# Query-rope pipeline of the attention phase: order of the three engines on the rope bank, a separate high-part buffer, and re-timed rope steps in the pair schedule

A Trainium2 kernel in raw Bass, reviewed for correctness before it was run.

## The reference

~~~python
import numpy as np
import jax
import jax.numpy as jnp
def _softmax(x, axis=-1):
    return jax.nn.softmax(x, axis=axis)
def _gelu(x):
    return jax.nn.gelu(x, approximate=True)
def _silu(x):
    return jax.nn.silu(x)
def _sigmoid(x):
    return jax.nn.sigmoid(x)
def _layernorm(x, axis=-1, eps=1e-05):
    m = jnp.mean(x, axis=axis, keepdims=True)
    v = jnp.var(x, axis=axis, keepdims=True)
    return (x - m) / jnp.sqrt(v + eps)
def _scatter_add(tgt, idx, src, axis=0):
    return tgt.at[idx].add(src)
def _segment_sum(src, seg, n):
    return jax.ops.segment_sum(src, seg, n)
kernel_name = 'mk_decoder_preln_d1_seqx_r4_b51232'
def setup_inputs(seed: int=0):
    np.random.seed(seed)
    _w = jnp.asarray
    def _rec_inputs():
        import jax
        import jax.numpy as jnp
        _rk = jax.random.key(seed)
        x = -0.000125 + 0.9999 * jax.random.normal(jax.random.fold_in(_rk, 1), (4, 512, 512), jnp.float32)
        _lenS = 512 - jax.random.randint(jax.random.fold_in(_rk, 7), (4,), 0, max(1, 512 // 4) + 1, jnp.int32)
        _lenS2 = 512 - jax.random.randint(jax.random.fold_in(_rk, 8), (4,), 0, max(1, 512 // 4) + 1, jnp.int32)
        fside_BxS2xS2_0 = -3.05549e-07 + 0.0199987 * jax.random.normal(jax.random.fold_in(_rk, 11), (4, 512, 512), jnp.float32)
        _ctx_1024P = jax.random.normal(jax.random.fold_in(_rk, 12), (4, 16, 256), jnp.float32)
        _ctx_1024c = jax.random.dirichlet(jax.random.fold_in(_rk, 512), 0.3 * jnp.ones((16,), jnp.float32), (4, 512))
        _ctx_1024t = jnp.einsum('bsk,bkd->bsd', _ctx_1024c, _ctx_1024P)
        _ctx_1024t = _ctx_1024t * jax.lax.rsqrt(jnp.mean(jnp.square(_ctx_1024t)) + 1e-12) * 0.953939
        ctx_1024 = 6.82029e-06 + 0.0200006 * (_ctx_1024t + 0.3 * jax.random.normal(jax.random.fold_in(_rk, 612), (4, 512, 256), jnp.float32))
        return (x, fside_BxS2xS2_0, ctx_1024)
    x, fside_BxS2xS2_0, ctx_1024 = _rec_inputs()
    def _L0_attn_setup():
        import jax, jax.numpy as jnp
        import numpy as np
        import math
        H = 16
        DN = 128
        DR = 64
        DV = 128
        Q_LORA = 384
        KV_LORA = 128
        EPS = 1e-06
        ROPE_BASE = 10000.0
        YARN_FACTOR = 16.0
        ORIG_MAX = 2048
        def rmsnorm(x, w):
            return x * jax.lax.rsqrt(jnp.mean(x * x, axis=-1, keepdims=True) + EPS) * w
        def rotate_half(x):
            h = x.shape[-1] // 2
            return jnp.concatenate([-x[..., h:], x[..., :h]], axis=-1)
        def yarn_cos_sin(L, dtype):
            pos2 = jnp.arange(0, DR, 2, dtype=jnp.float32)
            inv_freq = 1.0 / ROPE_BASE ** (pos2 / DR)
            wavelen = 2.0 * jnp.pi / inv_freq
            ramp = jnp.clip((ORIG_MAX / wavelen - 1.0) / (4.0 - 1.0), 0.0, 1.0)
            inv_freq = inv_freq * (1.0 - ramp) + inv_freq / YARN_FACTOR * ramp
            t = jnp.arange(L, dtype=jnp.float32)
            freqs = jnp.outer(t, inv_freq)
            emb = jnp.concatenate([freqs, freqs], axis=-1)
            attn_factor = 0.1 * math.log(YARN_FACTOR) + 1.0
            cos = (jnp.cos(emb) * attn_factor)[None, :, None, :].astype(dtype)
            sin = (jnp.sin(emb) * attn_factor)[None, :, None, :].astype(dtype)
            return (cos, sin)
        key = jax.random.key(seed)
        ks = jax.random.split(key, 8)
        s = 0.02
        hid = 512
        return {'x': jax.random.normal(ks[0], (2, 512, hid), jnp.float32), 'w_qa': jax.random.normal(ks[1], (hid, Q_LORA), jnp.float32) * s, 'q_norm_w': jnp.ones((Q_LORA,), jnp.float32), 'w_qb': jax.random.normal(ks[2], (Q_LORA, H * (DN + DR)), jnp.float32) * s, 'w_kva': jax.random.normal(ks[3], (hid, KV_LORA + DR), jnp.float32) * s, 'kv_norm_w': jnp.ones((KV_LORA,), jnp.float32), 'w_kvb': jax.random.normal(ks[4], (KV_LORA, H * (DN + DV)), jnp.float32) * s, 'w_o': jax.random.normal(ks[5], (H * DV, hid), jnp.float32) * s}
    _L0_attn_all = _L0_attn_setup()
    _L0_attn_in = {k: v for k, v in _L0_attn_all.items() if k in ('w_qa', 'q_norm_w', 'w_qb', 'w_kva', 'kv_norm_w', 'w_kvb', 'w_o')}
    del _L0_attn_all
    def _L0_xattn_setup():
        import jax, jax.numpy as jnp
        import numpy as np
        EPS = 1e-06
        QMAX = 127.0
        def _smooth_quant_linear(x, w):
            amax_x = jnp.max(jnp.abs(x), axis=0)
            amax_w = jnp.max(jnp.abs(w), axis=0)
            s = jnp.sqrt(jnp.maximum(amax_x, EPS) / jnp.maximum(amax_w, EPS))
            s = jnp.maximum(s, EPS)
            xs = x / s
            ws = w * s
            x_scale = jnp.maximum(jnp.max(jnp.abs(xs), axis=-1, keepdims=True), EPS) / QMAX
            w_scale = jnp.maximum(jnp.max(jnp.abs(ws), axis=-1, keepdims=True), EPS) / QMAX
            x_q = jnp.clip(jnp.round(xs / x_scale), -QMAX, QMAX)
            w_q = jnp.clip(jnp.round(ws / w_scale), -QMAX, QMAX)
            return x_q @ w_q.T * x_scale * w_scale.T
        def _expert_forward(xe, guw, dw):
            h = _smooth_quant_linear(xe, guw)
            gate, up = jnp.split(h, 2, axis=-1)
            a = jax.nn.silu(gate) * up
            return _smooth_quant_linear(a, dw)
        key = jax.random.key(seed)
        k1, k2, k3 = jax.random.split(key, 3)
        E, T, D, I = (8, 512, 512, 256)
        x = jax.random.normal(k1, (E, T, D), dtype=jnp.float32)
        gate_up_weight = jax.random.normal(k2, (E, 2 * I, D), dtype=jnp.float32) * 0.02
        down_weight = jax.random.normal(k3, (E, D, I), dtype=jnp.float32) * 0.02
        return {'x': x, 'gate_up_weight': gate_up_weight, 'down_weight': down_weight}
    _L0_xattn_all = _L0_xattn_setup()
    _L0_xattn_in = {k: v for k, v in _L0_xattn_all.items() if k in ()}
    del _L0_xattn_all
    def _L0_ffn_setup():
        import jax, jax.numpy as jnp
        import numpy as np
        B, S, D, E, FF, TOPK = (4, 512, 512, 8, 128, 2)
        key = jax.random.key(seed)
        k0, k1, k2, k3, k4 = jax.random.split(key, 5)
        x = jax.random.normal(k0, (B, S, D), dtype=jnp.float32)
        router_w = jax.random.normal(k1, (E, D), dtype=jnp.float32) * 0.02
        w1 = jax.random.normal(k2, (E, D, FF), dtype=jnp.float32) * 0.02
        w2 = jax.random.normal(k3, (E, FF, D), dtype=jnp.float32) * 0.02
        w3 = jax.random.normal(k4, (E, D, FF), dtype=jnp.float32) * 0.02
        return {'x': x, 'router_w': router_w, 'w1': w1, 'w2': w2, 'w3': w3}
    _L0_ffn_all = _L0_ffn_setup()
    _L0_ffn_in = {k: v for k, v in _L0_ffn_all.items() if k in ('router_w', 'w1', 'w2', 'w3')}
    del _L0_ffn_all
    return {'x': x, 'fside_BxS2xS2_0': fside_BxS2xS2_0, 'ctx_1024': ctx_1024, 'L0_attn_w_qa': _L0_attn_in['w_qa'], 'L0_attn_q_norm_w': _L0_attn_in['q_norm_w'], 'L0_attn_w_qb': _L0_attn_in['w_qb'], 'L0_attn_w_kva': _L0_attn_in['w_kva'], 'L0_attn_kv_norm_w': _L0_attn_in['kv_norm_w'], 'L0_attn_w_kvb': _L0_attn_in['w_kvb'], 'L0_attn_w_o': _L0_attn_in['w_o'], 'L0_ffn_router_w': _L0_ffn_in['router_w'], 'L0_ffn_w1': _L0_ffn_in['w1'], 'L0_ffn_w2': _L0_ffn_in['w2'], 'L0_ffn_w3': _L0_ffn_in['w3']}
def reference(x, fside_BxS2xS2_0, ctx_1024, L0_attn_w_qa, L0_attn_q_norm_w, L0_attn_w_qb, L0_attn_w_kva, L0_attn_kv_norm_w, L0_attn_w_kvb, L0_attn_w_o, L0_ffn_router_w, L0_ffn_w1, L0_ffn_w2, L0_ffn_w3):
    import jax
    import jax.numpy as jnp
    def _L0_attn_ref(x, w_qa, q_norm_w, w_qb, w_kva, kv_norm_w, w_kvb, w_o):
        import jax, jax.numpy as jnp
        import numpy as np
        import math
        H = 16
        DN = 128
        DR = 64
        DV = 128
        Q_LORA = 384
        KV_LORA = 128
        EPS = 1e-06
        ROPE_BASE = 10000.0
        YARN_FACTOR = 16.0
        ORIG_MAX = 2048
        def rmsnorm(x, w):
            return x * jax.lax.rsqrt(jnp.mean(x * x, axis=-1, keepdims=True) + EPS) * w
        def rotate_half(x):
            h = x.shape[-1] // 2
            return jnp.concatenate([-x[..., h:], x[..., :h]], axis=-1)
        def yarn_cos_sin(L, dtype):
            pos2 = jnp.arange(0, DR, 2, dtype=jnp.float32)
            inv_freq = 1.0 / ROPE_BASE ** (pos2 / DR)
            wavelen = 2.0 * jnp.pi / inv_freq
            ramp = jnp.clip((ORIG_MAX / wavelen - 1.0) / (4.0 - 1.0), 0.0, 1.0)
            inv_freq = inv_freq * (1.0 - ramp) + inv_freq / YARN_FACTOR * ramp
            t = jnp.arange(L, dtype=jnp.float32)
            freqs = jnp.outer(t, inv_freq)
            emb = jnp.concatenate([freqs, freqs], axis=-1)
            attn_factor = 0.1 * math.log(YARN_FACTOR) + 1.0
            cos = (jnp.cos(emb) * attn_factor)[None, :, None, :].astype(dtype)
            sin = (jnp.sin(emb) * attn_factor)[None, :, None, :].astype(dtype)
            return (cos, sin)
        B, L, _ = x.shape
        q = rmsnorm(x @ w_qa, q_norm_w) @ w_qb
        q = q.reshape(B, L, H, DN + DR)
        q_nope, q_rope = (q[..., :DN], q[..., DN:])
        kv = x @ w_kva
        kv_c, k_rope = (kv[..., :KV_LORA], kv[..., KV_LORA:])
        kv = rmsnorm(kv_c, kv_norm_w) @ w_kvb
        kv = kv.reshape(B, L, H, DN + DV)
        k_nope, v = (kv[..., :DN], kv[..., DN:])
        k_rope = jnp.broadcast_to(k_rope[:, :, None, :], (B, L, H, DR))
        cos, sin = yarn_cos_sin(L, x.dtype)
        q_rope = q_rope * cos + rotate_half(q_rope) * sin
        k_rope = k_rope * cos + rotate_half(k_rope) * sin
        q = jnp.concatenate([q_nope, q_rope], axis=-1)
        k = jnp.concatenate([k_nope, k_rope], axis=-1)
        scale = 1.0 / math.sqrt(DN + DR)
        scores = jnp.einsum('blhd,bmhd->bhlm', q, k) * scale
        mask = jnp.tril(jnp.ones((L, L), bool))
        scores = jnp.where(mask[None, None], scores, jnp.array(-1e+30, scores.dtype))
        attn = jax.nn.softmax(scores, axis=-1)
        out = jnp.einsum('bhlm,bmhd->blhd', attn, v)
        return out.reshape(B, L, H * DV) @ w_o
    def _L0_xattn_ref(x, gate_up_weight, down_weight):
        import jax, jax.numpy as jnp
        import numpy as np
        EPS = 1e-06
        QMAX = 127.0
        def _smooth_quant_linear(x, w):
            amax_x = jnp.max(jnp.abs(x), axis=0)
            amax_w = jnp.max(jnp.abs(w), axis=0)
            s = jnp.sqrt(jnp.maximum(amax_x, EPS) / jnp.maximum(amax_w, EPS))
            s = jnp.maximum(s, EPS)
            xs = x / s
            ws = w * s
            x_scale = jnp.maximum(jnp.max(jnp.abs(xs), axis=-1, keepdims=True), EPS) / QMAX
            w_scale = jnp.maximum(jnp.max(jnp.abs(ws), axis=-1, keepdims=True), EPS) / QMAX
            x_q = jnp.clip(jnp.round(xs / x_scale), -QMAX, QMAX)
            w_q = jnp.clip(jnp.round(ws / w_scale), -QMAX, QMAX)
            return x_q @ w_q.T * x_scale * w_scale.T
        def _expert_forward(xe, guw, dw):
            h = _smooth_quant_linear(xe, guw)
            gate, up = jnp.split(h, 2, axis=-1)
            a = jax.nn.silu(gate) * up
            return _smooth_quant_linear(a, dw)
        return jax.vmap(_expert_forward)(x, gate_up_weight, down_weight)
    def _L0_ffn_ref(x, router_w, w1, w2, w3):
        import jax, jax.numpy as jnp
        import numpy as np
        B, S, D, E, FF, TOPK = (4, 512, 512, 8, 128, 2)
        bsz, seq, dim = x.shape
        num_experts = router_w.shape[0]
        x_flat = x.reshape(-1, dim)
        expert_scores = x_flat @ router_w.T
        top_scores, selected = jax.lax.top_k(expert_scores, TOPK)
        top_scores = jax.nn.softmax(top_scores.astype(jnp.float32), axis=-1).astype(x.dtype)
        flat_expert_idx = selected.reshape(-1)
        num_tokens_per_expert = jnp.bincount(flat_expert_idx, length=num_experts)
        sorted_indices = jnp.argsort(flat_expert_idx, stable=True)
        scatter_indices = sorted_indices // TOPK
        x_gathered = x_flat[scatter_indices]
        scores_sorted = top_scores.reshape(-1)[sorted_indices]
        xb = x_gathered.astype(jnp.bfloat16)
        gs = num_tokens_per_expert.astype(jnp.int32)
        w1b = w1.astype(jnp.bfloat16)
        w2b = w2.astype(jnp.bfloat16)
        w3b = w3.astype(jnp.bfloat16)
        x1 = jax.lax.ragged_dot(xb, w1b, gs)
        x3 = jax.lax.ragged_dot(xb, w3b, gs)
        h = jax.nn.silu(x1) * x3
        routed = jax.lax.ragged_dot(h, w2b, gs).astype(x.dtype)
        weighted = routed * scores_sorted[:, None]
        out_flat = jnp.zeros_like(x_flat).at[scatter_indices].add(weighted)
        return out_flat.reshape(bsz, seq, dim)
    x = x + _L0_attn_ref(_layernorm(x, axis=-1), L0_attn_w_qa, L0_attn_q_norm_w, L0_attn_w_qb, L0_attn_w_kva, L0_attn_kv_norm_w, L0_attn_w_kvb, L0_attn_w_o)
    x = x + _L0_xattn_ref(_layernorm(x, axis=-1), fside_BxS2xS2_0, ctx_1024)
    x = x + _L0_ffn_ref(_layernorm(x, axis=-1), L0_ffn_router_w, L0_ffn_w1, L0_ffn_w2, L0_ffn_w3)
    return x
_drawn_inputs = setup_inputs
def setup_inputs(seed=0):
    import zlib
    import numpy as np
    out = dict(_drawn_inputs(seed))
    spreads = {'L0_attn_q_norm_w': (1.0, 0.6), 'L0_attn_kv_norm_w': (1.0, 0.6)}
    factors = {'L0_attn_w_qa': 8.0,
     'L0_attn_w_qb': 8.0,
     'L0_ffn_router_w': 3.733,
     'L0_ffn_w1': 3.288,
     'L0_ffn_w2': 3.208,
     'L0_ffn_w3': 3.214}
    for name, (base, spread) in spreads.items():
        noise = np.random.default_rng([zlib.crc32(name.encode()), seed]).standard_normal(out[name].shape)
        drawn = base * np.exp(spread * noise) if base else spread * noise
        out[name] = jnp.asarray(drawn.astype(out[name].dtype))
    for name, factor in factors.items():
        out[name] = (out[name] * factor).astype(out[name].dtype)
    return out
~~~

## The kernel before

This version failed with a data race:

~~~text
PsumBankConflict: PSUM bank conflict (core 0): Activation READ(bank6) and the earlier DVE READ(bank6) both use PSUM bank 6, partitions 32-63, and nothing orders them: the earlier instruction is DVE instruction #238 and engine Activation is only synchronized with DVE instructions through #237. Two engines may not access one 2048-byte PSUM bank within the same 32-partition quadrant at the same time, reads included and whether or not their bytes overlap (here partitions 0-127 on DVE and 32-63 on Activation): the bank is one single-ported RAM per partition and the hardware does not arbitrate. On trn2 the NEFF runs to completion and NRT reports TRAINIUM_NC_ERROR_TYPE_PSUM_COLLISION (NRT_EXEC_COMPLETED_WITH_ERR, code 1004), a colliding read can return corrupted data and a colliding Activation or DVE write is mostly dropped; measured for every pairing of a PE write, an Activation read or write and a DVE read or write in one block, clean across quadrants and across banks. Order the two with a semaphore wait, or put them on different banks. (neuron-cc's scheduler fences such pairs, in a pass concourse does not run; Tile serializes the accesses to each PSUM bank.)
Prior Instruction I-4301 : DVE TensorTensor wait:S[r_mm]>=1 out=[dt.float32@arena_set+32768:[[52400, 128], [1, 512]]] in=[dt.float32@bank6_set:[[512, 128], [1, 512]], dt.float32@arena_set+20224:[[52400, 128], [1, 512]]] op=AluOpType.mult  update:S[r_rot]++1
[cut]
~~~

Parts that the change does not touch are left out, as marked.

~~~python
import concourse.bass as bass
from concourse import mybir
from contextlib import ExitStack
import math
B, L, D = 4, 512, 512
P = 128
TB = L // P
NT = B * TB
DC = D // P
H, DN, DR, DV = 16, 128, 64, 128
QL, KVL = 384, 128
QC = QL // P
AW = QL + KVL + DR
NPAIR = B * H // 2
GH = 8
E, FF = 8, 128
INNER = 256
PSCALE = 4096.0
ROUND = 12582912.0
QMAX = 127.0
def decoder_layer(nc, x, fside, ctxw, w_qa, q_norm_w, w_qb, w_kva, kv_norm_w, w_kvb, w_o,
                  router_w, w1, w2, w3, rope_tab, out):
    fp32, fp16, bf16, u32 = mybir.dt.float32, mybir.dt.float16, mybir.dt.bfloat16, mybir.dt.uint32
    ALU, ACT, AX = mybir.AluOpType, mybir.ActivationFunctionType, mybir.AxisListType
    RMAX = bass.bass_isa.ReduceOp.max
    es = ExitStack()
    def sem(name):
        return es.enter_context(nc.semaphore(name))
    def at(t, off, n):
        return t[:, off:off + n] if isinstance(off, int) else t[:, bass.ds(off, n)]
    x1_dram = nc.dram_tensor("x_after_attention", (B, L, D), fp32, kind="Internal").ap()
    with es:
        ident16 = es.enter_context(nc.sbuf_tensor("ident16", [P, P], fp16))
        identb = es.enter_context(nc.sbuf_tensor("identb", [P, P], bf16))
        identf = es.enter_context(nc.sbuf_tensor("identf", [P, P], fp32))
        maskb = es.enter_context(nc.sbuf_tensor("maskb", [P, P], bf16))
        scal = es.enter_context(nc.sbuf_tensor("scal", [P, 40], fp32))
        banks = [es.enter_context(nc.psum_tensor(f"bank{i}", [P, 512], fp32)) for i in range(8)]
# ... lines 39 to 52 left out
        ARENA = 52400
        arena = es.enter_context(nc.sbuf_tensor("arena", [P, ARENA], fp32))
# ... lines 55 to 61 left out
        WA = take(2 * DC * AW, fp16)
        WQ = take(2 * QC * H * DN, fp16)
        WR = take(2 * QC * H * DR, fp16)
        early_free = place[0]
        WO = take(2 * H * D, fp16)
        ROPE = take(2 * TB * DR)
        COST, SINT = take(L), take(L)
        fixed = place[0]
        OT = take(2 * 2 * GH * L, fp16)
        CT_N, CN_N, KR_N = 2 * (QC + 1) * L, 2 * TB * KVL, 3 * L
        ODD_AT = 2 * place[0]
        take(CT_N + CN_N + KR_N, fp16)
        RT1 = take(L)
        PF = take(10 * P)
        PH = take(20 * P, fp16)
        XA_AT = place[0]
        XA = take(TB * D)
        RSW = take(L)
        PT = take(2 * 2 * TB * L, fp16)
        prepared = place[0]
        EVEN_AT = 2 * place[0]
        take(CT_N + CN_N + KR_N, fp16)
        arena16 = arena[:, :].bitcast(fp16)
        XT = take(D)
        QN = take(2 * 2 * L, fp16)
        QR_AT = place[0]
        QR = take(2 * 3 * L, fp16)
        ROPEF = arena[:, QR_AT:QR_AT + 2 * TB * 2 * DR]
        XN = take(D)
        XH = take(2 * D, fp16)
        XNT = take(2 * D, fp16)
        CF = take(QL + KVL)
        CH = take(2 * (QL + KVL), fp16)
        KF = take(2 * DR)
        KN = take(3 * P, fp16)
# ... lines 97 to 103 left out
        carry = small[:, 19:20]
        square_out = take(QL + KVL, fp16)
        SO = arena[:, early_free:early_free + H * D]
        place[0] = fixed
        SB = take(QC * H * (DN + DR))
        SK = take(H * (DN + DV))
        HB = take(2 * 2 * QC * DN, fp16)
        HK = take(2 * 2 * 2 * P, fp16)
        assert place[0] <= XA_AT
        place[0] = XA_AT + TB * D
        SA = take(DC * AW)
        HO = take(2 * 2 * D, fp16)
        HBT = take(2 * 2 * QC * P, fp16)
        HKT = take(2 * 2 * 2 * P, fp16)
# ... lines 118 to 130 left out
        xt_in, ln_stat, ln_agg, ln_var, ln_rstd, xn_made, xn_hi, xn_lo = (
            sem(n) for n in ("xt_in", "ln_stat", "ln_agg", "ln_var", "ln_rstd", "xn_made", "xn_hi", "xn_lo"))
        xn_t, xn_te, qa_mm, kv_mm, sq_done, sv_made, srq_made = (
            sem(n) for n in ("xn_t", "xn_te", "qa_mm", "kv_mm", "sq_done", "sv_made", "srq_made"))
        cf_made, ch_hi, ch_lo, kr_own, kr_made, cn_made, ct_t, kr_t, ct_te, kr_te = (
            sem(n) for n in ("cf_made", "ch_hi", "ch_lo", "kr_own", "kr_made", "cn_made", "ct_t", "kr_t", "ct_te", "kr_te"))
        srq_pow = sem("srq_pow")
        s_mm, s_max, s_bias, s_exp, s_rc, s_hi, s_lo = (
            sem(n) for n in ("s_mm", "s_max", "s_bias", "s_exp", "s_rc", "s_hi", "s_lo"))
        pt_in = [sem(f"pt_in{k}") for k in range(TB)]
        s_r4 = sem("s_r4")
        pv_mm, o_hi, o_lo, qn_mm, qn_hi, qn_lo = (sem(n) for n in ("pv_mm", "o_hi", "o_lo", "qn_mm", "qn_hi", "qn_lo"))
        r_mm, r_swap, r_rot, r_sin, r_sum, r_hi, r_split = (
            sem(n) for n in ("r_mm", "r_swap", "r_rot", "r_sin", "r_sum", "r_hi", "r_split"))
        tab_t, tab_made = sem("tab_t"), sem("tab_made")
        y_mm, y_added, xa_in, xa_out = sem("y_mm"), sem("y_added"), sem("xa_in"), sem("xa_out")
        TRI = ((0, 0), (0, 1), (1, 0))
        S_BANKS, T_BANK, O_BANK, Y_BANK, Q_BANK, R_BANK, P_BANK = (0, 1, 2), 2, 3, 4, 5, 6, 7
        bank16 = [b_[:, :].bitcast(fp16) for b_ in banks]
        bankb = [b_[:, :].bitcast(bf16) for b_ in banks]
        def place_of(par):
            if isinstance(par, int):
                return ODD_AT if par else EVEN_AT
            return ((par + 1) & 1) * (EVEN_AT - ODD_AT) + ODD_AT
        def rows_of(par, first, n, rows, tile):
            v = at(arena16, place_of(par) + first, n).rearrange("p (a q) -> p a q", a=rows)
            return v[:, :, tile * P:(tile + 1) * P] if isinstance(tile, int) else v[:, :, bass.ds(tile * P, P)]
        def part_ct(par, tile):
            return rows_of(par, 0, CT_N, 2 * (QC + 1), tile)
        def part_cn(par, tile):
            return rows_of(par, CT_N, CN_N, 2, tile)
        def part_kr(par, tile):
            return rows_of(par, CT_N + CN_N, KR_N, 3, tile)
        def ct(par, hl, chunk, tok, n):
            return at(arena16, place_of(par) + ((hl * 4 + chunk) * L + tok), n)
        def cn(par, hl, tile):
            return at(arena16, place_of(par) + (CT_N + (hl * TB + tile) * P), P)
        def kr(par, kind, tok, n):
            return at(arena16, place_of(par) + (CT_N + CN_N + kind * L + tok), n)
        def wq(hl, chunk, head):
            return at(WQ, (hl * QC + chunk) * H * DN + head * DN, DN)
# ... lines 172 to 177 left out
        def qn(h, hl, tok, n):
            return QN[:, (h * 2 + hl) * L + tok:(h * 2 + hl) * L + tok + n]
        def qr(par, kind, tok, n):
            return QR[:, (par * 3 + kind) * L + tok:(par * 3 + kind) * L + tok + n]
        def pt(hp, hl, kt, q, n):
            o = ((hp * TB + kt) * 2 + hl) * L + q
# ... lines 184 to 198 left out
        PROJECT = {(0, 6): (4, range(0, 4)), (1, 0): (5, range(4, 6)), (1, 2): (5, range(6, 8)),
                   (1, 5): (4, range(0, 1)), (1, 6): (4, range(1, 5)), (0, 0): (5, range(5, 8))}
        ADD = {(1, 3): 5, (0, 1): 5}
        def started(q):
            return not (isinstance(q, int) and q < 0)
        XALL_AT = XA_AT - (B - 1) * TB * D
        XALL = arena[:, XALL_AT:XALL_AT + NT * D]
        place[0] = 0
        WF = [take(TB * D) for _ in range(2)]
        WC = [take(TB * INNER) for _ in range(2)]
# ... lines 209 to 213 left out
        NX = [take(TB * D) for _ in range(2)]
        HF = [take(TB * D) for _ in range(2)]
        WSB = [take(D) for _ in range(1)]
# ... lines 217 to 219 left out
        SG = [take(TB * INNER) for _ in range(2)]
        AG = [take(TB * INNER) for _ in range(2)]
        QX = [take(TB * D, bf16) for _ in range(2)]
        QXT = [take(DC * L, bf16) for _ in range(2)]
        QWT = [take(DC * L, bf16) for _ in range(2)]
        DIAG = [take(2 * D) for _ in range(2)]
        WSB.append(take(D))
        RWN = take(D)
        RT = take(DC * E)
        sm = [take(100) for _ in range(2)]
        AMT = [t[:, 0:32] for t in sm]
        AM = [t[:, 32:40] for t in sm]
        SS, RS = [t[:, 40:44] for t in sm], [t[:, 44:48] for t in sm]
        XM, WM = [t[:, 48:52] for t in sm], [t[:, 52:56] for t in sm]
        IV = [t[:, 56:60] for t in sm]
# ... lines 235 to 238 left out
        MXT = take(D)
        XT32, XTB = take(D), take(D, bf16)
        MSG = take(E * FF)
        MH = take(E * FF, bf16)
        MHT = take(E * FF, bf16)
# ... lines 244 to 246 left out
        IX = ms[:, 64:72].bitcast(u32)
# ... lines 248 to 266 left out
        LIN = ((D, 0), (INNER, 1))
# ... lines 268 to 306 left out
        def later_pool(pool):
# ... lines 308 to 313 left out
            def scaled(r, l, u):
                wid = LIN[l][0]
                W = WF[u] if l == 0 else WC[u]
# ... lines 317 to 321 left out
            with pool.Fori(0, B // 2) as r:
# ... lines 323 to 339 left out
                X = at(XALL, batch_of(r, 0) * TB * D, TB * D)
# ... lines 341 to 360 left out
        def later_act(act):
            act.preload_act_table_set("silu_and_others")
            act.wait_ge(y_added, NPAIR)
            act.wait_ge(w1_in, DC * 16)
            act.activation(W1B, W1S, ACT.Copy).then_inc(w_cast, 1)
            act.wait_ge(w3_in, DC * 16)
            act.activation(W3B, W3S, ACT.Copy).then_inc(w_cast, 1)
            def rounded(r, l, u, kind):
                wid, li = LIN[l][0], layer_of(r, l, u)
# ... lines 370 to 374 left out
                for t in range(TB):
                    act.wait_ge(made, li * TB + t + 1)
                    act.activation(QX[u][:, t * D:t * D + wid], rows[:, t * stride:t * stride + wid], ACT.Copy,
                                   bias=-ROUND).then_inc(done, 1)
            def transposed(r, l, u, kind):
# ... lines 380 to 382 left out
                for t in range(TB):
                    act.wait_ge(tr, li * TB + t + 1)
                    act.activation(dst[u].rearrange("p (c q) -> p c q", c=DC)[:, 0:c, t * P:(t + 1) * P],
                                   bankb[4 * u + t % 2][:, 0:wid].rearrange("p (c q) -> p c q", c=c),
                                   ACT.Copy).then_inc(te, 1)
            def output_scales(r, l, u):
                act.wait_ge(w_row, layer_of(r, l, u) + 1)
                act.activation(WSB[u], banks[4 * u + 2][:, :], ACT.Copy).then_inc(wsb_made, 1)
            def silu(r, u):
                for t in range(TB):
# ... lines 393 to 395 left out
            with act.Fori(0, B // 2) as r:
                for l in range(2):
                    for u in range(2):
                        wid, li = LIN[l][0], layer_of(r, l, u)
                        act.wait_ge(v_bc, li * 2 + 2)
                        act.activation(WSB[u][:, 0:wid], banks[4 * u + 3][:, 0:wid], ACT.Copy).then_inc(s_row, 1)
                    rounded(r, l, 0, 0)
                    rounded(r, l, 1, 0)
# ... lines 404 to 415 left out
            act.wait_ge(w2_in, 16)
            act.activation(W2B, W1S, ACT.Copy).then_inc(w_cast, 1)
            def front(n):
                act.wait_ge(m_t, n + 1)
                act.activation(XTB, banks[0][:, :], ACT.Copy).then_inc(m_tb, 1)
                act.activation(XT32, banks[0][:, :], ACT.Copy).then_inc(m_t32, 1)
            def silus(n):
                act.wait_ge(m_x, 2 * n + 1)
# ... lines 424 to 426 left out
            def evac(n):
                act.wait_ge(m_ht, n + 1)
                act.activation(MHT, bankb[6], ACT.Copy).then_inc(m_hte, 1)
            front(0)
            silus(0)
# ... lines 432 to 439 left out
        def later_dve(dve):
# ... lines 441 to 448 left out
            def norm_batch(r, u):
                s = r * 2 + u
                X = at(XALL, batch_of(r, u) * TB * D, TB * D)
# ... lines 452 to 463 left out
                for t in range(TB):
                    dve.tensor_scalar(NX[u][:, t * D:(t + 1) * D], xall(batch_of(r, u) * TB + t),
                                      qmv[:, 2 * t:2 * t + 1], qrs[:, t:t + 1], ALU.subtract, ALU.mult)\
                        .then_inc(q_norm, 1)
            def scales(r, l, u):
# ... lines 469 to 526 left out
            def outputs(r, l, u):
# ... lines 528 to 535 left out
                if l == 1 and u == 1:
                    dve.wait_ge(l_out, li * TB + TB)
                    X = at(XALL, batch_of(r, u) * TB * D, TB * D)
# ... lines 539 to 570 left out
            def apply(n):
                dve.wait_ge(m_rstd, n + 1)
                if not (isinstance(n, int) and n == 0):
                    dve.wait_ge(m_t, n)
                dve.tensor_scalar(MXT, xall(n), mmv[:, 0:1], mrs, ALU.subtract, ALU.mult).then_inc(m_norm, 1)
            def norm(n):
                stats(n)
                apply(n)
            def route(n):
# ... lines 580 to 583 left out
                link(dve.max(MX, SCO))
                dve.tensor_tensor(DZ, MX[:, 1:2], MX[:, 0:1], ALU.subtract).then_inc(m_dz, 1)
                link(dve.max_index(IX, MX, SCO))
                link(dve.tensor_copy(IXF, IX))
# ... lines 588 to 815 left out
        def _(pool):
# ... lines 817 to 827 left out
            pool.affine_select(out=maskb[:, :], in_=maskb[:, :], compare_op=ALU.is_ge, fill=-1e30, base=0,
                               pattern=[[-1, P]], channel_multiplier=1).then_inc(const_made, 1)
            def prep_rstd(n):
                pool.wait_ge(ln_var, n + 1)
                pool.tensor_tensor(rstd, veps, half[:, 0:1], ALU.pow).then_inc(ln_rstd, 1)
            def prep_norm(n):
                pool.wait_ge(sv_made, n + 1)
                pool.tensor_tensor(srq, sv, half[:, 0:2], ALU.pow).then_inc(srq_pow, 1)
            def bias(G, g):
                pool.wait_ge(s_max, G + 1)
                k = g & 3
                pool.tensor_tensor(NB[:, k:k + 1], NEGM[:, k:k + 1], sc_exp, ALU.mult).then_inc(s_bias, 1)
            def rope_sum(i):
                pool.wait_ge(r_swap, i + 1)
                pool.tensor_tensor(RSW, RSW, SINT, ALU.mult).then_inc(r_sin, 1)
                pool.wait_ge(r_rot, i + 1)
                pool.wait_ge(r_sin, i + 1)
                pool.tensor_tensor(RT1, RT1, RSW, ALU.add).then_inc(r_sum, 1)
            def rope_split(i, par):
                pool.wait_ge(r_hi, i + 1)
                for h in range(2):
                    a, o = h * DR, (par * 3 + h) * L
                    last = pool.tensor_tensor(QR[a:a + DR, (par * 3 + 2) * L:(par * 3 + 3) * L], RT1[a:a + DR, :],
                                              QR[a:a + DR, o:o + L], ALU.subtract)
                last.then_inc(r_split, 1)
            def pair(i, j, first=False, last=False, prep=None):
                for g in range(8):
                    bias(8 * i + g, g)
                    if not last:
                        if g == 4:
                            rope_sum(i + 1)
                        if g == 6:
                            rope_split(i + 1, 1 - j)
                    if prep is not None and j == 0:
                        if g == 0:
                            prep_rstd(prep[0])
                        if g == 3:
                            prep_norm(prep[0])
            prep_rstd(0)
            pool.wait_ge(amax_done, 1)
            pool.partition_all_reduce(amx[:, 0:3], amax[:, 0:3], P, RMAX).then_inc(amax_all, 1)
            for n in range(TB):
                if n + 1 < TB:
                    prep_rstd(n + 1)
                prep_norm(n)
            pool.wait_ge(amax_done, 2)
            pool.partition_all_reduce(amx[:, 3:5], amax[:, 3:5], P, RMAX).then_inc(amax_all, 1)
            pool.wait_ge(tab_made, 2)
            rope_sum(0)
            rope_split(0, 0)
            walk(pair)
            later_pool(pool)
        @block.scalar
        def _(act):
            act.preload_act_table_set("exp_and_others")
            def split_head(h, hp):
                if not (isinstance(h, int) and h < 2):
                    act.wait_ge(hw_t, 2 * h - 2)
                B3 = SB.rearrange("p (c h n) -> p c h n", c=QC, h=H)
                src = B3[:, :, h:h + 1, :] if isinstance(h, int) else B3[:, :, bass.ds(h, 1), :]
                src = src.rearrange("p c a n -> p c (a n)")
                act.activation(HB[:, hp * 768:hp * 768 + 384].rearrange("p (c n) -> p c n", c=QC),
                               src[:, :, 0:DN], ACT.Copy, scale=ainv[:, 3:4])
                R3 = WR[:, 0:QC * H * DR].rearrange("p (c n) -> p c n", c=QC)
                dst = R3[:, :, h * DR:(h + 1) * DR] if isinstance(h, int) else R3[:, :, bass.ds(h * DR, DR)]
                act.activation(dst, src[:, :, DN:DN + DR], ACT.Copy, scale=ainv[:, 3:4])
                for kv in range(2):
                    last = act.activation(HK[:, hp * 512 + kv * 256:hp * 512 + kv * 256 + P],
                                          at(SK, h * 256 + kv * P, P), ACT.Copy, scale=ainv[:, 1 + kv:2 + kv])
                last.then_inc(hw_hi, 1)
            def split_out(h, hp):
                if not (isinstance(h, int) and h < 2):
                    act.wait_ge(hw_o, h - 1)
                act.activation(HO[:, hp * 1024:hp * 1024 + D], at(SO, h * D, D), ACT.Copy,
                               scale=ainv[:, 4:5]).then_inc(ho_hi, 1)
            def transposed(h, hp):
                act.wait_ge(hw_t, 2 * h + 2)
                act.activation(HKT[:, hp * 512:(hp + 1) * 512], bank16[1 + 4 * hp][:, 0:512], ACT.Copy).then_inc(hw_tek, 1)
            def head_products(h, hp):
                act.wait_ge(hw_q, h + 1)
                q3 = WQ[:, 0:QC * H * DN].rearrange("p (c n) -> p c n", c=QC)
                act.activation(q3[:, :, bass.ds(h * DN, DN)], banks[2 + 4 * hp][:, 0:384].rearrange("p (c n) -> p c n", c=QC),
                               ACT.Copy).then_inc(hw_qh, 1)
                act.wait_ge(hw_o, h + 1)
                act.activation(wo(0, h), banks[3 + 4 * hp][:, :], ACT.Copy).then_inc(hw_oh, 1)
            def all_heads():
                act.wait_ge(units, 2)
# ... lines 915 to 929 left out
            def prep_hi(n):
                act.wait_ge(xn_made, n + 1)
                if not (isinstance(n, int) and n == 0):
                    act.wait_ge(xn_t, n)
                act.activation(XH[:, 0:D], XN, ACT.Copy).then_inc(xn_hi, 1)
            def prep_te(n, bank=P_BANK):
                act.wait_ge(xn_t, n + 1)
                act.activation(XNT, bank16[bank][:, :], ACT.Copy).then_inc(xn_te, 1)
            def prep_squares(n):
                act.wait_ge(qa_mm, n + 1)
# ... lines 940 to 943 left out
            def prep_scale(n):
                act.wait_ge(srq_made, n + 1)
                if not (isinstance(n, int) and n == 0):
                    act.wait_ge(ch_lo, n)
                act.activation(CF[:, 0:QL], banks[P_BANK][:, 0:QL], ACT.Copy, scale=srq[:, 0:1])
                act.activation(CF[:, QL:QL + KVL], banks[Y_BANK][:, 0:KVL], ACT.Copy,
                               scale=srq[:, 1:2]).then_inc(cf_made, 1)
            def prep_cn(n, par, tile):
                act.wait_ge(ch_lo, n + 1)
                act.activation(part_cn(par, tile), CH.rearrange("p (l c) -> p l c", l=2)[:, :, QL:QL + KVL],
                               ACT.Copy).then_inc(cn_made, 1)
            def exps(G, g):
                k = g & 3
# ... lines 957 to 962 left out
            def out_hi(Hd, gpar, slot):
                act.wait_ge(pv_mm, Hd + 1)
                act.activation(ot(gpar, 0, slot, 0, L), banks[O_BANK][:, :], ACT.Copy).then_inc(o_hi, 1)
            def qn_hi_(Hd, h):
                act.wait_ge(qn_mm, Hd + 1)
                act.activation(qn(h, 0, 0, L), banks[Q_BANK][:, :], ACT.Copy).then_inc(qn_hi, 1)
            def rope_swap(i):
                act.wait_ge(r_mm, i + 1)
                if i > 0:
                    act.wait_ge(r_sum, i)
                for a in range(0, P, 64):
                    for o in (0, 32):
                        last = act.activation(RSW[a + o:a + o + 32, :], banks[R_BANK][a + 32 - o:a + 64 - o, :], ACT.Copy)
                last.then_inc(r_swap, 1)
            def rope_hi(i, par):
                act.wait_ge(r_sum, i + 1)
                for h in range(2):
                    o = (par * 3 + h) * L
                    for a in range(0, P, DR):
                        last = act.activation(QR[a:a + DR, o:o + L], RT1[h * DR:(h + 1) * DR, :], ACT.Copy)
                last.then_inc(r_hi, 1)
            def pair(i, j, first=False, last=False, prep=None):
                G = 8 * i
                for g in range(8):
                    if g == 5 and not first:
                        Hd = 2 * i - 1
                        out_hi(Hd, (Hd >> 3) & 1, Hd & 7)
                    if g == 0 and not first:
                        Hd = 2 * i - 2
                        out_hi(Hd, (Hd >> 3) & 1, Hd & 7)
                    if g == 2:
                        qn_hi_(2 * i + 1, 1)
                    if g == 6 and not last:
                        qn_hi_(2 * i + 2, 0)
                    exps(G + g, g)
                    if prep is not None and (j, g) == (0, 4):
                        prep_scale(prep[0])
                    if prep is not None and j == 0:
                        if g == 0:
                            prep_hi(prep[0])
                        if g == 1:
                            prep_te(prep[0])
                        if g == 3:
                            prep_squares(prep[0])
                        if g == 7:
                            prep_cn(*prep)
                    if g == 3 and not last:
                        rope_swap(i + 1)
                    if g == 5 and not last:
                        rope_hi(i + 1, 1 - j)
            prep_hi(0)
            act.wait_ge(units, 1)
            act.activation(WA[:, 0:DC * AW], SA, ACT.Copy, scale=ainv[:, 0:1]).then_inc(wa_hi, 1)
            prep_te(0, T_BANK)
            act.wait_ge(tab_t, 1)
            act.activation(COST, banks[0][:, :], ACT.Copy).then_inc(tab_made, 1)
            act.activation(SINT, banks[1][:, :], ACT.Copy).then_inc(tab_made, 1)
            for n in range(TB):
                if n + 1 < TB:
                    prep_hi(n + 1)
                prep_squares(n)
                if n + 1 < TB:
# ... lines 1025 to 1027 left out
                if n < QC:
                    act.wait_ge(wb_in, 16)
                    act.wait_ge(nw_in, 32)
                    w = SB[:, n * 3072:(n + 1) * 3072]
                    act.activation(w, w, ACT.Copy, scale=qnw[:, n:n + 1]).then_inc(normed, 1)
            all_heads()
            rope_swap(0)
            rope_hi(0, 0)
            qn_hi_(0, 0)
            walk(pair)
# ... lines 1038 to 1041 left out
        def _(dve):
# ... lines 1043 to 1047 left out
            def units_of_latents():
# ... lines 1049 to 1059 left out
                dve.scalar_tensor_tensor(out=WA[:, DC * AW:2 * DC * AW], in0=SA, scalar=ainv[:, 0:1],
                                         in1=WA[:, 0:DC * AW], op0=ALU.mult, op1=ALU.subtract).then_inc(wa_lo, 1)
            def units_of_heads():
                dve.wait_ge(amax_all, 2)
# ... lines 1064 to 1067 left out
            def split_head(h, hp):
# ... lines 1069 to 1073 left out
                dve.scalar_tensor_tensor(out=b2[:, 1], in0=src[:, :, 0:DN], scalar=ainv[:, 3:4],
                                         in1=b2[:, 0], op0=ALU.mult, op1=ALU.subtract)
                def r3(hl):
                    w = WR[:, hl * QC * H * DR:(hl + 1) * QC * H * DR].rearrange("p (c n) -> p c n", c=QC)
                    return w[:, :, h * DR:(h + 1) * DR] if isinstance(h, int) else w[:, :, bass.ds(h * DR, DR)]
                dve.scalar_tensor_tensor(out=r3(1), in0=src[:, :, DN:DN + DR], scalar=ainv[:, 3:4],
                                         in1=r3(0), op0=ALU.mult, op1=ALU.subtract)
                for kv in range(2):
                    o = hp * 512 + kv * 256
                    last = dve.scalar_tensor_tensor(out=HK[:, o + P:o + 2 * P], in0=at(SK, h * 256 + kv * P, P),
                                             scalar=ainv[:, 1 + kv:2 + kv], in1=HK[:, o:o + P],
                                                    op0=ALU.mult, op1=ALU.subtract)
                last.then_inc(hw_lo, 1)
            def split_out(h, hp):
                dve.wait_ge(ho_hi, h + 1)
                o = hp * 1024
                dve.scalar_tensor_tensor(out=HO[:, o + D:o + 2 * D], in0=at(SO, h * D, D), scalar=ainv[:, 4:5],
                                         in1=HO[:, o:o + D], op0=ALU.mult, op1=ALU.subtract).then_inc(ho_lo, 1)
            def transposed(h, hp):
                dve.wait_ge(hw_t, 2 * h + 1)
                dve.tensor_copy(HBT[:, hp * 768:(hp + 1) * 768], bank16[4 * hp][:, 0:768]).then_inc(hw_teb, 1)
            def head_products(h, hp):
# ... lines 1096 to 1098 left out
                dve.tensor_tensor(q3l[:, :, bass.ds(h * DN, DN)], banks[2 + 4 * hp][:, 0:384].rearrange("p (c n) -> p c n", c=QC),
                                  q3[:, :, bass.ds(h * DN, DN)], ALU.subtract).then_inc(hw_ql, 1)
                dve.wait_ge(hw_oh, h + 1)
                dve.tensor_tensor(wo(1, h), banks[3 + 4 * hp][:, :], wo(0, h), ALU.subtract).then_inc(hw_ol, 1)
            def all_heads():
                units_of_heads()
# ... lines 1105 to 1132 left out
            def prep_xn(n):
                dve.wait_ge(ln_rstd, n + 1)
                src = XA[:, n * D:(n + 1) * D] if isinstance(n, int) and n < TB else XT
                dve.tensor_scalar(XN, src, mv[:, 0:1], rstd, ALU.subtract, ALU.mult).then_inc(xn_made, 1)
            def prep_lo(n):
                dve.wait_ge(xn_hi, n + 1)
                dve.tensor_tensor(XH[:, D:2 * D], XN, XH[:, 0:D], ALU.subtract).then_inc(xn_lo, 1)
            def prep_var(n):
                dve.wait_ge(sq_done, n + 1)
# ... lines 1142 to 1157 left out
            def prep_rope_sum(n):
# ... lines 1159 to 1166 left out
                dve.wait_ge(kr_own, 4 * n + 4)
                dve.tensor_tensor(KN[:, DR:P], KF[:, DR:2 * DR], KN[:, 0:DR], ALU.subtract).then_inc(kr_made, 1)
            def prep_split(n):
                dve.wait_ge(cf_made, n + 1)
# ... lines 1171 to 1174 left out
                dve.wait_ge(ch_hi, n + 1)
                dve.tensor_tensor(CH[:, 512:1024], CF, CH[:, 0:512], ALU.subtract).then_inc(ch_lo, 1)
            def prep_out(n, par, tile, bank=P_BANK):
                dve.wait_ge(ct_t, n + 1)
                dve.tensor_copy(part_ct(par, tile), bank16[bank].rearrange("p (a q) -> p a q", a=8))\
                    .then_inc(ct_te, 1)
                dve.wait_ge(kr_t, n + 1)
                dve.tensor_copy(part_kr(par, tile), bank16[R_BANK][:, 0:3 * P].rearrange("p (a q) -> p a q", a=3))\
                    .then_inc(kr_te, 1)
            def row_max(G, g):
# ... lines 1185 to 1201 left out
            def probs_lo(G, g):
                k = g & 3
                dve.wait_ge(s_hi, G + 1)
                dve.scalar_tensor_tensor(out=ph_part(k, 1), in0=pf(k).rearrange("p (t c) -> p t c", c=P),
                                         scalar=R4[:, k:k + 1], in1=ph_part(k, 0), op0=ALU.mult,
                                         op1=ALU.subtract).then_inc(s_lo, 1)
            def out_lo(Hd, gpar, slot):
                dve.wait_ge(o_hi, Hd + 1)
                dve.tensor_tensor(ot(gpar, 1, slot, 0, L), banks[O_BANK][:, :], ot(gpar, 0, slot, 0, L),
                                  ALU.subtract).then_inc(o_lo, 1)
            def qn_lo_(Hd, h):
                dve.wait_ge(qn_hi, Hd + 1)
                dve.tensor_tensor(qn(h, 1, 0, L), banks[Q_BANK][:, :], qn(h, 0, 0, L), ALU.subtract).then_inc(qn_lo, 1)
            def rotate(i):
                dve.wait_ge(r_mm, i + 1)
                if not (isinstance(i, int) and i == 0):
                    dve.wait_ge(r_split, i)
                dve.tensor_tensor(RT1, banks[R_BANK][:, :], COST, ALU.mult).then_inc(r_rot, 1)
            def add_y(q):
                dve.wait_ge(y_mm, q + 1)
                dve.wait_ge(xa_in, 16 * (q >> 3) + 16)
                xa = at(XA, (q & 3) * D, D)
                dve.scalar_tensor_tensor(out=xa, in0=banks[Y_BANK][:, :], scalar=sc_y, in1=xa, op0=ALU.mult,
                                         op1=ALU.add).then_inc(y_added, 1)
            def pair(i, j, first=False, last=False, prep=None):
                G = 8 * i
                for g in range(8):
                    row_max(G + g, g)
                    if g > 0:
                        row_scale(G + g - 1, g - 1)
                    elif not first:
                        row_scale(G - 1, 7)
                    if g == 2:
                        qn_lo_(2 * i + 1, 1)
                    if g == 4 and not last:
                        rotate(i + 1)
                    if g == 5 and not first:
                        Hd = 2 * i - 1
                        out_lo(Hd, (Hd >> 3) & 1, Hd & 7)
                    if g == 6 and not last:
                        qn_lo_(2 * i + 2, 0)
                    if prep is not None and j == 0:
                        if g == 0:
                            prep_ln(prep[0])
                        if g == 1:
                            prep_lo(prep[0])
                    if g > 0:
                        probs_hi(i, g - 1)
                        probs_lo(G + g - 1, g - 1)
                    elif not first:
                        probs_hi(i - 1, 7)
                        probs_lo(G - 1, 7)
                    if prep is not None and j == 0:
                        if g == 0:
                            prep_xn(prep[0])
                        if g == 3:
                            prep_var(prep[0])
                            prep_rope(prep[0], prep[2])
                            prep_srq(prep[0])
                            prep_rope_sum(prep[0])
                        if g == 5:
                            prep_split(prep[0])
                    if g == 0 and not first:
                        Hd = 2 * i - 2
                        out_lo(Hd, (Hd >> 3) & 1, Hd & 7)
# ... lines 1267 to 1305 left out
            dve.wait_ge(tab_made, 2)
            rotate(0)
            qn_lo_(0, 0)
            walk(pair)
# ... lines 1310 to 1318 left out
        def _(pe):
# ... lines 1320 to 1374 left out
                            w = (b * DC + c) * AW + lo
                            last = pe.matmul(banks[bank][:, 0:wid], XNT[:, (a * DC + c) * P:(a * DC + c + 1) * P],
                                             WA[:, w:w + wid], start=(k == 0), stop=(k == 3 * DC - 1))
                            k += 1
                    last.then_inc(done, 1)
            def prep_t2(n, i=None, bank=P_BANK):
                pe.wait_ge(ch_lo, n + 1)
                for a in range(8):
                    last = pe.transpose(bank16[bank][:, a * P:(a + 1) * P], CH[:, a * P:(a + 1) * P], ident16[:, :])
                last.then_inc(ct_t, 1)
                pe.wait_ge(kr_made, n + 1)
                if i is not None:
                    pe.wait_ge(r_swap, i + 1)
                    pe.wait_ge(r_rot, i + 1)
                for a in range(3):
                    last = pe.transpose(bank16[R_BANK][:, a * P:(a + 1) * P], KN[:, a * P:(a + 1) * P],
                                        ident16[:, :])
                last.then_inc(kr_t, 1)
            def rope_mm(i, prep=None):
                if prep is not None:
                    pe.wait_ge(kr_te, prep[0] + 1)
                bp = (i >> 3) & 1
                pe.wait_ge(ct_te, 4 * (i >> 3) + 4)
                if i > 0:
                    pe.wait_ge(r_swap, i)
                    pe.wait_ge(r_rot, i)
                k = 0
                for c in range(QC):
                    for a, b in TRI:
                        last = pe.matmul(banks[R_BANK][:, :], wr(b, c, i & 7), ct(bp, a, c, 0, L),
                                         start=(k == 0), stop=(k == 3 * QC - 1))
                        k += 1
                last.then_inc(r_mm, 1)
            def rope_tables():
                pe.wait_ge(tab_in, 32)
                for n in range(2 * TB):
                    last = pe.transpose(banks[n // TB][:, n % TB * P:(n % TB + 1) * P], ROPEF[:, n * P:(n + 1) * P],
# ... lines 1412 to 1424 left out
            def scores(i, j, g):
# ... lines 1426 to 1429 left out
                if g == 0:
                    pe.wait_ge(r_hi, i + 1)
                    pe.wait_ge(r_split, i + 1)
                    pe.wait_ge(kr_te, 4 * (i >> 3) + 4)
                if not (isinstance(i, int) and i == 0 and g < 3):
# ... lines 1435 to 1534 left out
_INS = ['x', 'fside_BxS2xS2_0', 'ctx_1024', 'L0_attn_w_qa', 'L0_attn_q_norm_w', 'L0_attn_w_qb', 'L0_attn_w_kva',
        'L0_attn_kv_norm_w', 'L0_attn_w_kvb', 'L0_attn_w_o', 'L0_ffn_router_w', 'L0_ffn_w1', 'L0_ffn_w2',
        'L0_ffn_w3']
def kernel(**inputs):
# ... lines 1539 to 1544 left out
    for name in _INS + ['rope_table']:
        a = rope_table() if name == 'rope_table' else _np.ascontiguousarray(inputs[name])
        arrays[f"in_{name}"] = a
        args.append(nc.dram_tensor(f"in_{name}", a.shape, _mybir.dt.from_np(a.dtype), kind="ExternalInput").ap())
    args.append(nc.dram_tensor("out_0", (B, L, D), _mybir.dt.float32, kind="ExternalOutput").ap())
# ... lines 1550 to 1553 left out
~~~

## The change

The change gives PSUM bank 6 one reader at a time. The Vector engine's `rotate` now starts only after the Scalar engine's `rope_swap`, so PE needs to wait on `r_rot` alone before it writes the bank again. A new fp16 buffer `RHI` holds the rounded high part of `RT1`, so the Pool engine can form the low part in one full-width subtract while the Scalar engine is still making its per-head copies into `QR`. The sum and the high part move to later groups of the pair (sine at 4, sum at 5, high and low parts at 6) so that the longer chain stays off the softmax path.

~~~diff
--- before.py
+++ after.py
@@ -76,8 +76,9 @@
         PH = take(20 * P, fp16)
         XA_AT = place[0]
         XA = take(TB * D)
         RSW = take(L)
+        RHI = take(L, fp16)
         PT = take(2 * 2 * TB * L, fp16)
         prepared = place[0]
         EVEN_AT = 2 * place[0]
         take(CT_N + CN_N + KR_N, fp16)
@@ -139,10 +140,10 @@
             sem(n) for n in ("s_mm", "s_max", "s_bias", "s_exp", "s_rc", "s_hi", "s_lo"))
         pt_in = [sem(f"pt_in{k}") for k in range(TB)]
         s_r4 = sem("s_r4")
         pv_mm, o_hi, o_lo, qn_mm, qn_hi, qn_lo = (sem(n) for n in ("pv_mm", "o_hi", "o_lo", "qn_mm", "qn_hi", "qn_lo"))
-        r_mm, r_swap, r_rot, r_sin, r_sum, r_hi, r_split = (
-            sem(n) for n in ("r_mm", "r_swap", "r_rot", "r_sin", "r_sum", "r_hi", "r_split"))
+        r_mm, r_swap, r_rot, r_sin, r_sum, r_own, r_hi, r_split = (
+            sem(n) for n in ("r_mm", "r_swap", "r_rot", "r_sin", "r_sum", "r_own", "r_hi", "r_split"))
         tab_t, tab_made = sem("tab_t"), sem("tab_made")
         y_mm, y_added, xa_in, xa_out = sem("y_mm"), sem("y_added"), sem("xa_in"), sem("xa_out")
         TRI = ((0, 0), (0, 1), (1, 0))
         S_BANKS, T_BANK, O_BANK, Y_BANK, Q_BANK, R_BANK, P_BANK = (0, 1, 2), 2, 3, 4, 5, 6, 7
@@ -836,26 +837,25 @@
             def bias(G, g):
                 pool.wait_ge(s_max, G + 1)
                 k = g & 3
                 pool.tensor_tensor(NB[:, k:k + 1], NEGM[:, k:k + 1], sc_exp, ALU.mult).then_inc(s_bias, 1)
-            def rope_sum(i):
+            def rope_sin(i):
                 pool.wait_ge(r_swap, i + 1)
                 pool.tensor_tensor(RSW, RSW, SINT, ALU.mult).then_inc(r_sin, 1)
+            def rope_sum(i):
                 pool.wait_ge(r_rot, i + 1)
                 pool.wait_ge(r_sin, i + 1)
                 pool.tensor_tensor(RT1, RT1, RSW, ALU.add).then_inc(r_sum, 1)
             def rope_split(i, par):
-                pool.wait_ge(r_hi, i + 1)
-                for h in range(2):
-                    a, o = h * DR, (par * 3 + h) * L
-                    last = pool.tensor_tensor(QR[a:a + DR, (par * 3 + 2) * L:(par * 3 + 3) * L], RT1[a:a + DR, :],
-                                              QR[a:a + DR, o:o + L], ALU.subtract)
-                last.then_inc(r_split, 1)
+                pool.wait_ge(r_own, i + 1)
+                pool.tensor_tensor(QR[:, (par * 3 + 2) * L:(par * 3 + 3) * L], RT1, RHI, ALU.subtract).then_inc(r_split, 1)
             def pair(i, j, first=False, last=False, prep=None):
                 for g in range(8):
                     bias(8 * i + g, g)
                     if not last:
                         if g == 4:
+                            rope_sin(i + 1)
+                        if g == 5:
                             rope_sum(i + 1)
                         if g == 6:
                             rope_split(i + 1, 1 - j)
                     if prep is not None and j == 0:
@@ -872,8 +872,9 @@
                 prep_norm(n)
             pool.wait_ge(amax_done, 2)
             pool.partition_all_reduce(amx[:, 3:5], amax[:, 3:5], P, RMAX).then_inc(amax_all, 1)
             pool.wait_ge(tab_made, 2)
+            rope_sin(0)
             rope_sum(0)
             rope_split(0, 0)
             walk(pair)
             later_pool(pool)
@@ -975,8 +976,11 @@
                         last = act.activation(RSW[a + o:a + o + 32, :], banks[R_BANK][a + 32 - o:a + 64 - o, :], ACT.Copy)
                 last.then_inc(r_swap, 1)
             def rope_hi(i, par):
                 act.wait_ge(r_sum, i + 1)
+                if i > 0:
+                    act.wait_ge(r_split, i)
+                act.activation(RHI, RT1, ACT.Copy).then_inc(r_own, 1)
                 for h in range(2):
                     o = (par * 3 + h) * L
                     for a in range(0, P, DR):
                         last = act.activation(QR[a:a + DR, o:o + L], RT1[h * DR:(h + 1) * DR, :], ACT.Copy)
@@ -992,8 +996,9 @@
                         out_hi(Hd, (Hd >> 3) & 1, Hd & 7)
                     if g == 2:
                         qn_hi_(2 * i + 1, 1)
                     if g == 6 and not last:
+                        rope_hi(i + 1, 1 - j)
                         qn_hi_(2 * i + 2, 0)
                     exps(G + g, g)
                     if prep is not None and (j, g) == (0, 4):
                         prep_scale(prep[0])
@@ -1007,10 +1012,8 @@
                         if g == 7:
                             prep_cn(*prep)
                     if g == 3 and not last:
                         rope_swap(i + 1)
-                    if g == 5 and not last:
-                        rope_hi(i + 1, 1 - j)
             prep_hi(0)
             act.wait_ge(units, 1)
             act.activation(WA[:, 0:DC * AW], SA, ACT.Copy, scale=ainv[:, 0:1]).then_inc(wa_hi, 1)
             prep_te(0, T_BANK)
@@ -1215,8 +1218,9 @@
             def rotate(i):
                 dve.wait_ge(r_mm, i + 1)
                 if not (isinstance(i, int) and i == 0):
                     dve.wait_ge(r_split, i)
+                dve.wait_ge(r_swap, i + 1)
                 dve.tensor_tensor(RT1, banks[R_BANK][:, :], COST, ALU.mult).then_inc(r_rot, 1)
             def add_y(q):
                 dve.wait_ge(y_mm, q + 1)
                 dve.wait_ge(xa_in, 16 * (q >> 3) + 16)
@@ -1232,10 +1236,8 @@
                     elif not first:
                         row_scale(G - 1, 7)
                     if g == 2:
                         qn_lo_(2 * i + 1, 1)
-                    if g == 4 and not last:
-                        rotate(i + 1)
                     if g == 5 and not first:
                         Hd = 2 * i - 1
                         out_lo(Hd, (Hd >> 3) & 1, Hd & 7)
                     if g == 6 and not last:
@@ -1250,8 +1252,10 @@
                         probs_lo(G + g - 1, g - 1)
                     elif not first:
                         probs_hi(i - 1, 7)
                         probs_lo(G - 1, 7)
+                    if g == 4 and not last:
+                        rotate(i + 1)
                     if prep is not None and j == 0:
                         if g == 0:
                             prep_xn(prep[0])
                         if g == 3:
@@ -1383,9 +1387,8 @@
                     last = pe.transpose(bank16[bank][:, a * P:(a + 1) * P], CH[:, a * P:(a + 1) * P], ident16[:, :])
                 last.then_inc(ct_t, 1)
                 pe.wait_ge(kr_made, n + 1)
                 if i is not None:
-                    pe.wait_ge(r_swap, i + 1)
                     pe.wait_ge(r_rot, i + 1)
                 for a in range(3):
                     last = pe.transpose(bank16[R_BANK][:, a * P:(a + 1) * P], KN[:, a * P:(a + 1) * P],
                                         ident16[:, :])
@@ -1395,9 +1398,8 @@
                     pe.wait_ge(kr_te, prep[0] + 1)
                 bp = (i >> 3) & 1
                 pe.wait_ge(ct_te, 4 * (i >> 3) + 4)
                 if i > 0:
-                    pe.wait_ge(r_swap, i)
                     pe.wait_ge(r_rot, i)
                 k = 0
                 for c in range(QC):
                     for a, b in TRI:
~~~

## The check

The check is the build for the chip, then a run in the instruction-level simulator with its race detector on. The run must end, and the outputs must be finite and agree with the reference within bounds. The ways it can end:

A. it passes
B. a data race: two accesses to the same memory (SBUF, PSUM or DRAM) that nothing orders, a PSUM bank conflict among them
C. a semaphore race: a wait that different increments can meet, or an increment or clear that is not ordered with a wait and can change what the wait sees
D. deadlock or hang: instructions wait on each other for ever, whether the build finds the cycle, the simulator stops, or the run times out
E. NaN or inf turns up in an output or on the way
F. wrong values: finite, but they differ from the reference by more than the check allows
G. a read of memory that was never written or still holds another tile's data, or an access out of bounds
H. the build refuses the kernel: no space, an operand or instruction that the hardware rules do not allow, or a check of the builder such as low-precision accumulation
I. the chip stops the program with an error

## The review, before the run

**Bank 6, the reported fault.** PE writes it in `rope_mm`, ACT reads it in `rope_swap`, and DVE reads it in `rotate`. `dve.wait_ge(r_swap, i + 1)` now puts the DVE read after the last of the four ACT copies. PE dropped its `r_swap` waits, but `r_rot` is incremented by an instruction that itself waited for `r_swap`. So `pe.wait_ge(r_rot, i)` covers both readers in `rope_mm`, and `pe.wait_ge(r_rot, i + 1)` does in `prep_t2`. `prep_out` reads the bank on DVE, and a `rope_mm` with `prep` waits for `kr_te`.

**RT1.** `r_split` no longer waits for `r_hi`, so it no longer proves that ACT's four `QR` copies have read `RT1`. The next `rotate` overwrites `RT1` after waiting for `r_split`. The new `r_swap` wait closes this hole: `rope_swap(i+1)` follows `rope_hi(i)` in ACT's stream. This holds for i = 0 and across pairs (swap at g=3, hi at g=6). Pool's reads are covered by `r_split`.

**RHI.** ACT writes it and increments `r_own`. Pool reads it after `pool.wait_ge(r_own, i + 1)`. ACT's next write waits `act.wait_ge(r_split, i)`, which is the right count for split i-1. `if i > 0` on a loop value is already used in `rope_swap`.

**QR.** ACT writes kinds 0 and 1 and Pool writes kind 2, so they are disjoint. PE waits for both `r_hi` and `r_split`. The slot's previous readers are the scores of pair i-1. They are finished because ACT has passed `exps(G+5)`, which follows `s_bias`, `s_max` and `s_mm` of pair i. The early `ROPEF` alias is ordered through `tab_t` and `tab_made`.

**RSW.** ACT rewrites it only after `r_sum`. Pool's sine and sum are linked by `r_sin`.

**Deadlock.**
- DVE at g=4 waits for ACT's swap at the end of g=3. That needs `exps(G+3)`, which rests on `row_max(G+3)` and on the PF slot released at DVE g=0; both are earlier.
- Pool's sum at g=5 follows `bias(G+5)`, which needs `row_max(G+5)`, after `rotate` in DVE order.
- ACT's `rope_hi` at g=6 needs that sum, and nothing on the path needs `exps(G+6)`.
- Pool's split at g=6 needs `row_max(G+6)`. The score bank for that group is released by `exps(G+3)`.
- Moving `rotate` behind `probs_lo(G+3)` adds only a dependency on an older PH slot.
- The start-up order (swap 0, rotate 0, sin 0, sum 0, hi 0, split 0) has no cycle.

**Numerics.** `RHI` and the `QR` copies round the same fp32 `RT1` to fp16 with ACT Copy. The low part is therefore unchanged, still with head h on its 64 partitions.

**Space, the place of least trust.** `RHI` adds 256 words.
- `XA_AT` stays at 35840, so `XALL` does not move. `RHI` occupies 38400 to 38656, and `prepared` goes from 42496 to 42752.
- The early staging buffers end with `HKT` at 42496, still below it.
- `RHI` lies over `SA`. Its readers finish before ACT gets through the rope sum.
- `KN` ends at 52032 and `square_out` takes 256, which makes 52288 of 52400. The small statistics in the omitted lines must fit in 112 words. `carry` at column 19 suggests a few dozen.

**Remaining doubt.** The earlier run stopped at `rotate(0)`, so it says nothing about the pair loop or the later phases. The visible readers there are chained: `out_lo` after `o_hi`, `qn_lo_` after `qn_hi`, and `exps` after `s_bias`. In the later phases some Vector reads of banks 4u+2 and 4u+3 are not shown.

Chances: A 71%, B 10%, C 1%, D 5%, E 1%, F 4%, G 2%, H 5%, I 1%.

Forecast: A

## The result

The version passed the check. It also gave the right result on a Trainium2 chip.

## Why

**Bank 6 in the start-up trip.** The earlier run decides this part. It stopped with a DVE TensorTensor carrying `wait:S[r_mm]>=1`, which is `rotate(0)`. The other access was an Activation read of partitions 32-63, which is the range that `rope_swap`'s first copy reads. For this bank both engines had waited for PE's `r_mm` only.

The new line `dve.wait_ge(r_swap, i + 1)` puts the DVE read after the last of the four ACT copies, because `r_swap` is incremented on the last one. The check now passes.

**Bank 6 toward PE.** PE lost `pe.wait_ge(r_swap, i)` in `rope_mm` and `pe.wait_ge(r_swap, i + 1)` in `prep_t2`. This rests on `r_rot` now implying `r_swap`: the instruction that increments `r_rot` sits behind the new wait. Without the DVE wait, `r_rot` would say nothing of ACT's reads, and their order before PE's writes would rest on other waits, such as `r_hi` in `scores` (not run).

**RT1.** `rope_split` used to wait for `r_hi`, so `r_split` proved that ACT had finished copying from `RT1` to `QR`. It now waits for `r_own`, which fires before those four copies.

`rotate(i)` overwrites `RT1` and still waits `dve.wait_ge(r_split, i)`, which now covers Pool's accesses and the `RHI` copy but not the `QR` copies. ACT's `QR` copies are covered by the new `r_swap` wait: `rope_swap(i)` at g == 3 of one pair follows `rope_hi(i-1)` at g == 6 of the pair before in ACT order. A second path covers them too: `scores` at g == 0 waits `pe.wait_ge(r_hi, i + 1)`, which in pair i-1 means that `rope_hi(i-1)` is done, and `rotate(i)` comes on DVE after row maxima of that pair, which need those scores (the wait in `row_max` is not printed). So the retargeted `r_split` probably did not by itself leave `RT1` open (not run).

**RHI.** ACT writes it and Pool reads it after `pool.wait_ge(r_own, i + 1)`. The reuse wait `act.wait_ge(r_split, i)` has the right count. It is already implied by `r_sum`, since Pool runs `rope_split(i-1)` before `rope_sum(i)`.

**Place in the instruction streams.** `rotate` now depends on ACT, so its position matters.
- ACT reaches `rope_swap(i + 1)` after `exps(G + 3)`.
- That needs Pool's `bias` of group 3, which waits for `s_max` from DVE's `row_max(G + 3)`.
- On DVE, `rotate(i + 1)` stands at g == 4, after `row_max(G + 3)`.
- On Pool, `rope_sin(i + 1)` stands at g == 4, after the bias of group 3.

Either one moved in front of its engine's group 3 work would close a cycle (not run). `rope_hi(i + 1, 1 - j)` at g == 6 waits for a sum that Pool makes at g == 5, after `bias(G + 5)`. Nothing on that path needs `exps(G + 6)`.

**Values.** `RHI` and the `QR` copies are ACT Copies of the same fp32 `RT1` to fp16. Row p of the low part is still `RT1` minus its own rounding, so the single full-width subtract gives what the two half-width ones gave.

**Space.** `RHI` stands after `XA`, so `XA_AT` stays at 35840 and `XALL` does not move. `RHI` at 38400-38656 lies over `SA` (37888-40192). `SA`'s DVE reader precedes `rotate(0)` in DVE order, and `rope_hi(0)` comes after `r_sum`. The build accepted the layout.

**What is not settled.** No run leaves out one of the moves. Whether splitting the sine from the sum, or placing `rotate` behind `probs_lo` was needed for anything but timing is unknown.

## On a chip

The chip run gave the right result, but one clean run shows one timing only. The Trainium skill's PSUM page says the hardware does not arbitrate a bank shared by two engines, so safety on other timings rests on the semaphore waits in the code: in the rope steps on bank 6 the chain `r_mm`, `r_swap`, `r_rot`, with `kr_t` and `kr_te` around `prep_t2`.

## The review in hindsight

The forecast was right. The deciding step was "`r_rot` is incremented by an instruction that itself waited for `r_swap`", which justifies the removed PE waits. Close behind it came the `RT1` paragraph, which noticed that `r_split` had lost part of its meaning and found a wait that replaces it. It did not see that `r_hi` in `scores` orders the same copies, so the hole it named was probably not open.

There are two other small flaws. The review gave `act.wait_ge(r_split, i)` as the guard on `RHI` without noting that `r_sum` already implies it. It also closed the overlay with "Its readers finish before ACT gets through the rope sum" and quoted no line. The chain is `SA`'s DVE reader, then `rotate(0)` on DVE, then `r_rot`, `r_sum` and `rope_hi(0)`.

The place of least trust, arena space, turned out to fit.

## What to carry to other kernels

When two engines read one PSUM bank, chaining the second reader behind the first can let the writer wait on the last reader alone; check that the last increment really sits behind the other reader. When a wait is retargeted to an earlier semaphore, list every buffer the old one protected and find what now orders each. When an instruction gains a cross-engine wait, recheck its place in its own stream against the work that the signalling engine needs first.
